# A change to a kernel

A Trainium2 kernel in Tile for eight cores. Each change is traced through the code before it is run; then its result is given, and at the end why.

## The inputs

From the reference program:

~~~python
kernel_name = 'mk_cond_seq_d1_seqx_r2_d9c5c8'
~~~

The reference program's inputs, by name, type and shape, before any split over the cores:

~~~text
x: bfloat16 [2, 2048, 512]
cond_1024: bfloat16 [2, 512]
L0_cond_Wc: bfloat16 [512, 3072]
L0_cond_bc: bfloat16 [3072]
L0_cond_Wq: bfloat16 [512, 512]
L0_cond_bq: bfloat16 [512]
L0_cond_Wk: bfloat16 [512, 512]
L0_cond_bk: bfloat16 [512]
L0_cond_Wv: bfloat16 [512, 512]
L0_cond_bv: bfloat16 [512]
L0_cond_Wo: bfloat16 [512, 512]
L0_cond_bo: bfloat16 [512]
L0_cond_W1: bfloat16 [512, 2048]
L0_cond_b1: bfloat16 [2048]
L0_cond_W2: bfloat16 [2048, 512]
L0_cond_b2: bfloat16 [512]
~~~

## The kernel

This version passes the check below.

~~~python
import contextlib
from concourse import bass, mybir
from concourse.libnrt import (
    TRN2_NUM_CORES_PER_NODE,
    PhysicalAddress,
    get_dma_mask_from_physical,
    logical_to_physical_core_id,
)
from concourse.kernels.custom_comms.operand import DstId, remote_transfer
BF = mybir.dt.bfloat16
F32 = mybir.dt.float32
ALU = mybir.AluOpType
AF = mybir.ActivationFunctionType
ET = mybir.EngineType
NODE = TRN2_NUM_CORES_PER_NODE
GROUPS = [list(range(8))]
S = 2048
H = 512
EPS = 1e-5
QB = 512
NQB = S // QB
NCH = 4
PSUM = bass.MemoryType.PSUM
def input_shard_spec():
    return {}
def _phys(arm, rank):
    node_id_4 = arm.node_id_4
    lg = arm.logical % NODE
    return logical_to_physical_core_id(lg - lg % 8 + rank, node_id_4 & 1, trn_type="TRN2")
def _pick(ps, pd, taken, n):
    free = get_dma_mask_from_physical(ps, pd) & ~taken
    mine = [e for e in range(16) if free >> e & 1][:n]
    assert len(mine) == n, (ps, pd, hex(free))
    return sum(1 << e for e in mine)
def kernel(tc, ins, outs):
    nc = tc.nc
    out = outs[0]
    ins = {k: v[(slice(None),) * len(v.shape)] for k, v in ins.items()}
    x = ins["x"].rearrange("b s f -> (b s) f")
    Wc, bc = ins["L0_cond_Wc"], ins["L0_cond_bc"]
    cond = ins["cond_1024"]
    Wq, Wk, Wv, Wo = (ins["L0_cond_W" + n] for n in "qkvo")
    bq, bk, bv, bo = (ins["L0_cond_b" + n] for n in "qkvo")
    W1, b1, W2, b2 = (ins["L0_cond_" + n] for n in ("W1", "b1", "W2", "b2"))
    pid = nc.sync.partition_id()
    bat = nc.sync.snap(pid // 4)
    grp = nc.sync.snap(pid % 4)
    es = contextlib.ExitStack()
    with es:
        es.enter_context(tc.manual_schedule(engines={ET.PE, ET.Activation, ET.SP, ET.DVE, ET.Pool}))
        cst = es.enter_context(tc.tile_pool(name="cst", bufs=1))
        sm = es.enter_context(tc.tile_pool(name="sm", bufs=6))
        pp = es.enter_context(tc.tile_pool(name="pp", bufs=6))
        yp = es.enter_context(tc.tile_pool(name="yp", bufs=2))
        ps_s = es.enter_context(tc.tile_pool(name="ps_s", bufs=3, space=PSUM))
        ps_a = es.enter_context(tc.tile_pool(name="ps_a", bufs=1, space=PSUM))
        ps_m = es.enter_context(tc.tile_pool(name="ps_m", bufs=1, space=PSUM))
        early = contextlib.ExitStack()
        def T(shape, dt, name):
            return cst.tile(shape, dt, name=name)
        def mm(o, l, r, a, z, **kw):
            nc.tensor.matmul(o, l, r, start=a, stop=z, **kw)
        def bank(shape, dt):
            return ps_m.tile(shape, dt, name="ps")
        kT = [T([128, 512], BF, f"kT{c}") for c in range(NCH)]
        kS = [T([128, 512], BF, f"kS{c}") for c in range(NCH)]
        qT = [T([128, 512], BF, f"qT{c}") for c in range(NCH)]
        qS = [T([128, 512], BF, f"qS{c}") for c in range(NCH)]
        va = [T([128, 4, 4, 33], BF, f"va{c}") for c in range(NCH)]
        xnT = [T([128, 4, 512], BF, f"xnT{c}") for c in range(NCH)]
        wcg = T([128, 4, 4 * H], BF, "wcg")
        wo = T([128, 4, H], BF, "wo")
        w1 = T([128, 4, 2048], BF, "w1")
        w2 = T([128, 16, H], BF, "w2")
        b1T = T([128, 16], BF, "b1T")
        bcT = T([128, 24], BF, "bcT")
        bcast = T([128, 4, H], BF, "bcast")
        xo = T([128, NQB, H], BF, "xo")
        gath = T([128, NQB, 8, H], BF, "gath")
        yall = T([128, NQB, 4, 128], BF, "yall")
        bqkv = T([128, 3], BF, "bqkv")
        wmk = T([128, 4, 192], BF, "wmk")
        wmq = T([128, 4, 192], BF, "wmq")
        wmv = T([128, 4, 128], BF, "wmv")
        cT = T([128, 4], BF, "cT")
        xs = early.enter_context(tc.tile_pool(name="xs", bufs=16))
        ea = early.enter_context(tc.tile_pool(name="ea", bufs=1))
        xw = early.enter_context(tc.tile_pool(name="xw", bufs=4))
        wca = ea.tile([128, 4, 1024], BF, name="wca")
        wqkv = [ea.tile([128, 4, 128], BF, name=f"w{n}") for n in "qkv"]
        Wcv = Wc.rearrange("(k p) n -> p k n", p=128)
        bcv = bc.rearrange("(j p) -> p j", p=128)
        nc.scalar.dma_start(out=wca[:, :, 0:512], in_=Wcv[:, :, 0:512])
        tiny = T([128, 1], F32, "tiny")
        nc.vector.memset(tiny[:], 0.0)
        nc.scalar.activation(tiny[:], tiny[:], AF.Exp)
        nc.scalar.dma_start(out=wca[:, :, 512:1024], in_=Wcv[:, :, 512:1024])
        xt = {}
        def load_x(t):
            xt[t] = xs.tile([128, H], BF, name="xx")
            nc.sync.dma_start(out=xt[t][:], in_=x[bass.ds(bat * S + t * 128, 128), :])
        def load_w(i, W):
            nc.sync.dma_start(out=wqkv[i][:], in_=W.rearrange("(k p) n -> p k n", p=128)[:, :, bass.ds(grp * 128, 128)])
        load_x(0)
        nc.sync.dma_start(out=cT[:], in_=cond[bass.ds(bat, 1), :].rearrange("o (k p) -> p (o k)", p=128))
        for t in range(1, 4):
            load_x(t)
        nc.sync.dma_start(out=bcT[:, 0:8], in_=bcv[:, 0:8])
        load_w(1, Wk)
        load_w(0, Wq)
        for i, bb in ((1, bk), (0, bq), (2, bv)):
            nc.sync.dma_start(out=bqkv[:, i:i + 1], in_=bb[bass.ds(grp * 128, 128)].unsqueeze(1))
        load_x(4)
        load_x(5)
        load_w(2, Wv)
        for t in range(6, 16):
            load_x(t)
        ident = T([128, 128], BF, "ident")
        nc.gpsimd.memset(ident[:], 0.0)
        nc.gpsimd.affine_select(out=ident[:], in_=ident[:], compare_op=ALU.not_equal, fill=1.0,
                                base=0, pattern=[[-1, 128]], channel_multiplier=1)
        mhalf = T([128, 4], F32, "mhalf")
        nc.gpsimd.memset(mhalf[:], -0.5)
        for c in range(NCH):
            nc.gpsimd.memset(va[c][:, :, :, 32:33], 1.0)
        warm = T([128, 512], BF, "warm")
        def warmup(n):
            ps = bank([128, 512], F32)
            for _ in range(n):
                mm(ps[:], warm[:, 0:128], warm[:], True, True)
        c6T = T([128, 24], F32, "c6T")
        def cond_cols(j0, j1, w, wo_):
            ps = bank([128, 512], F32)
            for j in range(j0, j1):
                for k in range(4):
                    mm(ps[:, j - j0:j - j0 + 1], w[:, k, j * 128 - wo_:(j + 1) * 128 - wo_], sT[:, k:k + 1], k == 0, k == 3)
            nc.vector.tensor_add(c6T[:, j0:j1], ps[:, 0:j1 - j0], bcT[:, j0:j1])
        def stats(src, mv):
            st = sm.tile([128, 6], F32, name="st")
            nc.vector.bn_stats(st[:], src)
            nc.vector.bn_aggr(mv, st[:])
        def rstd(mv, rs, n):
            ve = sm.tile([128, 4], F32, name="ve")
            nc.vector.tensor_scalar_add(ve[:, 0:n], mv, EPS)
            nc.gpsimd.tensor_tensor(rs, ve[:, 0:n], mhalf[:, 0:n], op=ALU.pow)
        xnt = {}
        lnp = {}
        def ln_stats(p):
            mv = sm.tile([128, 4, 2], F32, name="mv")
            rs = sm.tile([128, 4], F32, name="rs")
            for i in range(2):
                stats(xt[2 * p + i][:], mv[:, i])
            rstd(mv[:, 0:2, 1], rs[:, 0:2], 2)
            lnp[p] = mv, rs
        def ln_norm(p, e1):
            mv, rs = lnp[p]
            for i, eng in ((0, nc.vector), (1, e1)):
                xnt[2 * p + i] = xw.tile([128, H], BF, name="xn")
                eng.tensor_scalar(xnt[2 * p + i][:], xt[2 * p + i][:], mv[:, i, 0:1], rs[:, i:i + 1],
                                  op0=ALU.subtract, op1=ALU.mult)
        def transposes(pt, t0):
            for i in range(2):
                for k in range(4):
                    nc.tensor.transpose(pt[:, k, i * 128:(i + 1) * 128], xnt[t0 + i][:, k * 128:(k + 1) * 128], ident[:])
        nc.vector.memset(warm[:], 0.0)
        warmup(16)
        mv0 = sm.tile([128, 4, 2], F32, name="mv")
        rs0 = sm.tile([128, 4], F32, name="rs")
        lnp[0] = mv0, rs0
        stats(xt[0][:], mv0[:, 0])
        stats(xt[1][:], mv0[:, 1])
        rstd(mv0[:, 0:2, 1], rs0[:, 0:2], 2)
        ec = T([128, 4], F32, "ec")
        nc.scalar.activation(ec[:], cT[:], AF.Exp, scale=-1.0)
        nc.vector.tensor_scalar_add(ec[:], ec[:], 1.0)
        rc = T([128, 4], F32, "rc")
        nc.vector.reciprocal(rc[:], ec[:])
        sT = T([128, 4], BF, "sT")
        nc.vector.tensor_mul(sT[:], rc[:], cT[:])
        stats(xt[2][:], mv0[:, 2])
        ln_norm(0, nc.vector)
        stats(xt[3][:], mv0[:, 3])
        rstd(mv0[:, 2:4, 1], rs0[:, 2:4], 2)
        lnp[1] = mv0[:, 2:4], rs0[:, 2:4]
        pt0 = ps_s.tile([128, 2, 4, 256], BF, name="sp")
        transposes(pt0[:, 0], 0)
        nc.scalar.activation(xnT[0][:, :, 0:256], pt0[:, 0], AF.Copy)
        cond_cols(0, 8, wca, 0)
        sc1 = T([128, 4], F32, "sc1")
        nc.vector.tensor_scalar_add(sc1[:], c6T[:, 4:8], 1.0)
        shb = T([128, 4], BF, "shb")
        nc.vector.tensor_copy(shb[:], c6T[:, 0:4])
        ln_norm(1, nc.vector)
        transposes(pt0[:, 1], 2)
        warmup(3)
        psb = bank([128, 512], F32)
        for i in (1, 0, 2):
            for k in range(4):
                mm(psb[:, i:i + 1], wqkv[i][:, k], shb[:, k:k + 1], k == 0, k == 3)
        cqkv = T([128, 3], F32, "cqkv")
        for k in range(4):
            nc.scalar.activation(wmq[:, k, 0:128], wqkv[0][:, k], AF.Copy, scale=sc1[:, k:k + 1])
        for k in range(4):
            nc.vector.tensor_scalar_mul(wmk[:, k, 0:128], wqkv[1][:, k], sc1[:, k:k + 1])
        nc.vector.tensor_copy(xnT[0][:, :, 256:512], pt0[:, 1])
        nc.vector.tensor_add(cqkv[:], psb[:, 0:3], bqkv[:])
        for k in range(4):
            nc.gpsimd.tensor_scalar_mul(wmv[:, k], wqkv[2][:, k], sc1[:, k:k + 1])
        def proj(ps, w, o, c):
            for k in range(4):
                mm(ps, w[:, k, o:o + 128], xnT[c][:, k], k == 0, k == 3)
        warmup(3)
        pkq = ps_s.tile([128, 2, 512], F32, name="sp")
        proj(pkq[:, 0], wmk, 0, 0)
        proj(pkq[:, 1], wmq, 0, 0)
        ln_stats(2)
        nc.vector.tensor_scalar_add(kT[0][:], pkq[:, 0], cqkv[:, 1:2])
        nc.scalar.activation(qT[0][:], pkq[:, 1], AF.Identity, bias=cqkv[:, 0:1])
        nc.gpsimd.tensor_copy(wmq[:, :, 128:192], wmq[:, :, 0:64])
        nc.vector.tensor_copy(wmk[:, :, 128:192], wmk[:, :, 0:64])
        ln_norm(2, nc.vector)
        ln_stats(3)
        def v_proj(c):
            ps = bank([128, 4, 128], F32)
            for t in range(4):
                for k in range(4):
                    mm(ps[:, t], xnT[c][:, k, t * 128:(t + 1) * 128], wmv[:, k], k == 0, k == 3)
            nc.vector.tensor_copy(va[c][:, :, :, 0:32], ps[:].rearrange("p t (h d) -> p t h d", h=4))
        def chunk_T(c, h):
            pt = bank([128, 4, 256], BF)
            transposes(pt, c * 4 + 2 * h)
            nc.vector.tensor_copy(xnT[c][:, :, h * 256:(h + 1) * 256], pt[:])
        def dup(dst, src):
            nc.sync.dma_start(out=dst[64:128, :], in_=src[0:64, :])
            nc.sync.dma_start(out=dst[0:64, :], in_=src[64:128, :])
        def chunk_K(c):
            ps = bank([128, 512], F32)
            proj(ps[:], wmk, 0, c)
            nc.vector.tensor_scalar_add(kT[c][:], ps[:], cqkv[:, 1:2])
            dup(kS[c], kT[c])
        def chunk_Q(c):
            ps = bank([128, 512], F32)
            proj(ps[:], wmq, 0, c)
            nc.vector.tensor_scalar_add(qT[c][:], ps[:], cqkv[:, 0:1])
            dup(qS[c], qT[c])
        seq = [(0, pr, 4 * c + 2 * d, c == 0 and d == 0, d == 1, c) for c in range(4) for pr in range(2) for d in range(2)]
        seq += [(q, pr, 2 * d, d == 0, d == 7, None) for q in range(1, NQB) for pr in range(2) for d in range(8)]
        seq = [(q, pr, kt, kt == 0 or (c is not None and kt % 4 == 0), last, c) for q, pr, kt, _, last, c in seq]
        NIT = len(seq)
        slots = {}
        ptl = {}
        accs = {}
        accS = [T([128, 4, 2, 33], F32, f"accS{p}") for p in range(2)]
        ys = {}
        def qk(j):
            q, pr, kt, _, _, _ = seq[j]
            a = ps_s.tile([128, 2, 512], F32, name="sp")
            b = yield_slot = None
            slots[j] = [a, None]
            return a
        def qk_mm(tile_, q, pr, kt, odd, plain):
            own = (pr == 0) != odd or plain
            if plain:
                base = pr * 64
            else:
                base = 64 if odd else 0
            k_, q_ = (kT, qT) if own else (kS, qS)
            for h in range(2):
                r = base + h * 32
                mm(tile_[:, h], k_[kt // 4][r:r + 32, (kt % 4) * 128:(kt % 4 + 1) * 128], q_[q][r:r + 32, :], True, True,
                   tile_position=(r, 0))
        def emit_qk(j):
            q, pr, kt, _, _, _ = seq[j]
            plain = j == 0
            a = ps_s.tile([128, 2, 512], F32, name="sp")
            b = ps_s.tile([128, 2, 512], F32, name="sp")
            qk_mm(a, q, pr, kt, False, plain)
            qk_mm(b, q, pr, kt + 1, True, plain)
            slots[j] = [a, b]
        def emit_exp(j, i):
            p = pp.tile([128, 2, 512], BF, name="p")
            nc.scalar.activation(p[:], slots[j][i][:], AF.Exp, scale=1.0 / 32.0)
            ptl[j, i] = p
        def emit_pv(j):
            q, pr, kt0, first, last, c = seq[j]
            if first:
                accs[0] = ps_a.tile([128, 4, 2, 33], F32, name="acc")
            acc = accs[0]
            for i in range(2):
                kt = kt0 + i
                p = ptl.pop((j, i))
                for h in range(2):
                    for s in range(4):
                        mm(acc[:, s, h], p[:, h, s * 128:(s + 1) * 128], va[kt // 4][:, kt % 4, pr * 2 + h],
                           first and i == 0 and h == 0 and s == 0, last and i == 1, skip_group_check=True)
            if not last:
                return
            if q not in ys:
                ys[q] = yp.tile([128, 4, 4, 32], BF, name="y")
            y = ys[q]
            src = acc
            if c is not None:
                if c == 0:
                    nc.vector.tensor_copy(accS[pr][:], acc[:])
                else:
                    nc.vector.tensor_add(accS[pr][:], acc[:], accS[pr][:])
                if c < 3:
                    return
                src = accS[pr]
            rl = sm.tile([128, 4, 2, 1], F32, name="rl")
            nc.vector.reciprocal(rl[:], src[:, :, :, 32:33])
            nc.vector.tensor_mul(y[:, :, pr * 2:pr * 2 + 2], src[:, :, :, 0:32], rl[:].broadcast_to([128, 4, 2, 32]))
        st = {}
        def y_T(q):
            pt = bank([128, 4, 128], BF)
            for s in range(4):
                nc.tensor.transpose(pt[:, s], ys[q][:, s].rearrange("p h d -> p (h d)"), ident[:])
            yT = yp.tile([128, 4, 128], BF, name="yT")
            nc.vector.tensor_scalar_add(yT[:], pt[:], cqkv[:, 2:3])
            exchange(q, yT)
        def exchange(q, yT):
            tcc = st["cc"]
            arr = tcc.sems[q]
            for arm in tc.SwitchCoreId([ET.Pool], n=4 * NODE):
                rank = arm.logical % 8
                me = arm.pa.phys
                taken = 0
                trs = []
                for s in range(4):
                    pd = _phys(arm, rank // 4 * 4 + s)
                    m = _pick(me, pd, taken, 4)
                    taken |= m
                    pa = PhysicalAddress.from_phys(pd)
                    trs.append(remote_transfer(dst_ids=[DstId(rid=arm.pa.rid, pnc=pa.pnc)], dma_engine_mask=m,
                                               remote_sem=arr.sem, src=yT[:, s], dst=yall[:, q, rank % 4]))
                tcc.remote_dma_fused(trs)
            tcc.wait_inc(arr, 16, acquire=[yall[:, q]])
        def gather(q, ot):
            tcc = st["cc"]
            arr = tcc.sems[4 + q]
            for arm in tc.SwitchCoreId([ET.Pool], n=4 * NODE):
                rank = arm.logical % 8
                pd = _phys(arm, 0)
                m = _pick(arm.pa.phys, pd, 0, 8)
                pa = PhysicalAddress.from_phys(pd)
                tcc.remote_dma_fused([remote_transfer(dst_ids=[DstId(rid=arm.pa.rid, pnc=pa.pnc)], dma_engine_mask=m,
                                                      remote_sem=arr.sem, src=ot[:], dst=gath[:, q, rank])])
                if rank == 0 and q == NQB - 1:
                    tcc.wait_inc(arr, 64, acquire=[gath[:, q]])
            if q == NQB - 1:
                store(q)
        def gather_wait(q):
            for arm in tc.SwitchCoreId([ET.Pool], n=4 * NODE):
                if arm.logical % 8 == 0:
                    st["cc"].wait_inc(st["cc"].sems[4 + q], 64, acquire=[gath[:, q]])
            store(q)
        def store(q):
            for b in range(2):
                nc.sync.dma_start(out=out[b, q * QB:(q + 1) * QB, :].rearrange("(s p) f -> p s f", p=128),
                                  in_=gath[:, q, b * 4:b * 4 + 4])
        def mlp(q):
            d = {}
            wk = st["wk"]
            def wo_mm():
                ps = bank([128, 512], F32)
                for g in range(4):
                    mm(ps[:], yall[:, q, g], wo[:, g], g == 0, g == 3)
                x1 = d["x1"] = wk.tile([128, H], F32, name="x1")
                nc.vector.tensor_add(x1[:], ps[:], xo[:, q])
                mv = sm.tile([128, 4, 2], F32, name="mv")
                rs = sm.tile([128, 4], F32, name="rs")
                stats(x1[:], mv[:, 0])
                rstd(mv[:, 0:1, 1], rs[:, 0:1], 1)
                xn = d["xn"] = wk.tile([128, H], BF, name="xn2")
                nc.vector.tensor_scalar(xn[:], x1[:], mv[:, 0, 0:1], rs[:, 0:1], op0=ALU.subtract, op1=ALU.mult)
                nc.vector.tensor_add(x1[:], x1[:], gbias[:, 1])
            def tr():
                xn = d["xn"]
                pt = bank([128, 4, 128], BF)
                for k in range(4):
                    nc.tensor.transpose(pt[:, k], xn[:, k * 128:(k + 1) * 128], ident[:])
                xm = d["xm"] = wk.tile([128, 4, 128], BF, name="xm")
                for k in range(4):
                    nc.vector.tensor_scalar(xm[:, k], pt[:, k], st["sc2"][:, k:k + 1], c6T[:, 12 + k:13 + k],
                                            op0=ALU.mult, op1=ALU.add)
                d["hb"] = wk.tile([128, 16, 128], F32, name="hb")
            def w1_mm(m4, ph=None):
                ph = bank([128, 4, 128], F32) if ph is None else ph.rearrange("p (m t) -> p m t", m=4)
                for mmi in range(4):
                    m = m4 * 4 + mmi
                    for k in range(4):
                        mm(ph[:, mmi], w1[:, k, m * 128:(m + 1) * 128], d["xm"][:, k], k == 0, k == 3)
                nc.vector.tensor_tensor(d["hb"][:, m4 * 4:m4 * 4 + 4], ph[:],
                                        b1T[:, m4 * 4:m4 * 4 + 4].unsqueeze(2).broadcast_to([128, 4, 128]), op=ALU.add)
            def gelu(a, z):
                if "hT" not in d:
                    d["hT"] = wk.tile([128, 16, 128], BF, name="hT")
                nc.scalar.activation(d["hT"][:, a:z], d["hb"][:, a:z], AF.Gelu)
            def w2_mm(i, n):
                if i == 0:
                    d["po"] = bank([128, 512], F32)
                for m in range(16 * i // n, 16 * (i + 1) // n):
                    mm(d["po"][:], d["hT"][:, m], w2[:, m], m == 0, m == 15)
                if i == n - 1:
                    ot = wk.tile([128, H], BF, name="ot")
                    nc.vector.tensor_add(ot[:], d["po"][:], d["x1"][:])
                    gather(q, ot)
            return wo_mm, tr, w1_mm, gelu, w2_mm
        wl = {}
        def load_gates(i):
            if i == 0:
                for a in range(2):
                    nc.sync.dma_start(out=wcg[:, :, a * 1024:(a + 1) * 1024], in_=Wcv[:, :, 1024 + a * 1024:2048 + a * 1024])
                nc.sync.dma_start(out=bcT[:, 8:24], in_=bcv[:, 8:24])
                for i_, src in enumerate((bc[1024:1536], bc[2560:3072], bo, b2)):
                    nc.sync.dma_start(out=bcast[:, i_], in_=src.unsqueeze(0).broadcast_to([128, H]))
            else:
                nc.sync.dma_start(out=wo[:], in_=Wo.rearrange("(k p) n -> p k n", p=128))
                for a in range(2):
                    nc.sync.dma_start(out=w1[:, :, a * 1024:(a + 1) * 1024],
                                      in_=W1.rearrange("(k p) n -> p k n", p=128)[:, :, a * 1024:(a + 1) * 1024])
                for a in range(2):
                    nc.sync.dma_start(out=w2[:, a * 8:a * 8 + 8],
                                      in_=W2.rearrange("(k p) n -> p k n", p=128)[:, a * 8:a * 8 + 8])
                nc.sync.dma_start(out=b1T[:], in_=b1.rearrange("(j p) -> p j", p=128))
                for q in range(NQB):
                    nc.sync.dma_start(out=xo[:, q], in_=x[bass.ds(bat * S + q * QB + grp * 128, 128), :])
        gb = T([128, 2, H], BF, "gb")
        gbias = T([128, 2, H], BF, "gbias")
        sTb = T([128, 4, 128], BF, "sTb")
        nc.gpsimd.tensor_copy(sTb[:], sT[:].unsqueeze(2).broadcast_to([128, 4, 128]))
        def cond2():
            cond_cols(12, 20, wcg, 1024)
            sc2 = st["sc2"] = T([128, 4], F32, "sc2")
            nc.vector.tensor_scalar_add(sc2[:], c6T[:, 16:20], 1.0)
        def gate(i):
            c0 = (0, 1536)[i]
            ps = bank([128, 512], F32)
            for k in range(4):
                mm(ps[:], sTb[:, k], wcg[:, k, c0:c0 + H], k == 0, k == 3)
            nc.vector.tensor_add(gb[:, i], ps[:], bcast[:, i])
            nc.vector.tensor_mul(gbias[:, i], gb[:, i], bcast[:, 2 + i])
            if i == 0:
                for k in range(4):
                    nc.vector.tensor_mul(wo[:, k], wo[:, k], gb[:, 0])
                for q in range(NQB):
                    nc.vector.tensor_add(xo[:, q], xo[:, q], gbias[:, 0])
            else:
                for k in range(16):
                    nc.gpsimd.tensor_mul(w2[:, k], w2[:, k], gb[:, 1])
        forced = {}
        def at(it, fn, *a):
            forced.setdefault(it, []).append((fn, a))
        for c in range(1, NCH):
            b0 = 4 * (c - 1)
            at(b0, chunk_K, c)
            at(b0 + 1, v_proj, c)
            if c < 3:
                at(b0 + 2, chunk_T, c + 1, 0)
                at(b0 + 3, chunk_T, c + 1, 1)
        pend = []
        def bg(start, gap, cost, fn, *a):
            pend.append((start, gap, cost, fn, a))
        bg(8, 1, 0.6, cond2)
        bg(10, 1, 1.05, chunk_Q, 1)
        bg(11, 1, 1.05, gate, 0)
        bg(12, 1, 1.05, gate, 1)
        bg(13, 1, 1.05, chunk_Q, 2)
        bg(14, 1, 1.05, chunk_Q, 3)
        bg(17, 1, 0.3, y_T, 0)
        def open_late():
            early.close()
            st["wk"] = es.enter_context(tc.tile_pool(name="wk", bufs=2))
            st["cc"] = es.enter_context(tc.collective(replica_groups=GROUPS, shared_outs=[yall[:], gath[:]], sems=2 * NQB))
        ms = {}
        def add_mlp(q, start):
            def first():
                ms[q] = mlp(q)
                ms[q][0]()
            bg(start, 1, 1.05, first)
            bg(0, 3, 0.3, lambda: ms[q][1]())
            for m4 in range(4):
                bg(0, 2 if m4 == 0 else 1, 1.05, lambda m4=m4: ms[q][2](m4))
            if m4 == 3:
                bg(0, 1, 0.0, lambda: ms[q][3](0, 16))
                for i in range(4):
                    bg(0, 2 if i == 0 else 1, 1.05, lambda i=i: ms[q][4](i, 4))
        add_mlp(0, 21)
        bg(33, 1, 0.3, y_T, 1)
        add_mlp(1, 37)
        bg(49, 1, 0.3, y_T, 2)
        bg(0, 1, 0, gather_wait, 0)
        add_mlp(2, 53)
        at(60, gather_wait, 1)
        emit_qk(0)
        psw = ps_s.tile([128, 2, 512], F32, name="sp")
        proj(psw[:, 0], wmk, 64, 0)
        proj(psw[:, 1], wmq, 64, 0)
        swb = T([128, 2], F32, "swb")
        nc.sync.dma_start(out=swb[64:128, :], in_=cqkv[0:64, 0:2])
        nc.sync.dma_start(out=swb[0:64, :], in_=cqkv[64:128, 0:2])
        nc.vector.tensor_scalar_add(kS[0][:], psw[:, 0], swb[:, 1:2])
        nc.vector.tensor_scalar_add(qS[0][:], psw[:, 1], swb[:, 0:1])
        v_proj(0)
        ln_norm(3, nc.vector)
        chunk_T(1, 0)
        chunk_T(1, 1)
        ln_stats(4)
        after = {0: [(ln_norm, 4), (ln_stats, 5)], 1: [(ln_norm, 5)], 3: [(ln_stats, 6)], 4: [(ln_norm, 6), (ln_stats, 7)],
                 5: [(ln_norm, 7)]}
        def zero_gath(i):
            nc.gpsimd.memset(gath[:, i // 8, i % 8], 0.0)
        last_it = -10
        spent = 0.0
        for j in range(NIT + 1):
            if j < NIT:
                emit_exp(j, 0)
            if j + 1 < NIT:
                emit_qk(j + 1)
            if j < NIT:
                emit_exp(j, 1)
            if j >= 1:
                emit_pv(j - 1)
            for fn, a in forced.get(j, ()):
                fn(*a)
            for fn, p in after.get(j, ()):
                if fn is ln_norm:
                    fn(p, nc.gpsimd)
                else:
                    fn(p)
            if j == 4:
                load_gates(0)
            if j == 9:
                load_gates(1)
            if 7 <= j < 15:
                for i in range(4 * (j - 7), 4 * (j - 7) + 4):
                    zero_gath(i)
            if j == 15:
                open_late()
            spent = max(spent - 0.85, -0.9)
            while pend and j >= pend[0][0] and j - last_it >= pend[0][1] and spent < 0.3:
                _, _, cost, fn, a = pend.pop(0)
                fn(*a)
                last_it = j
                spent += cost
        y_T(3)
        for _, _, _, fn, a in pend:
            fn(*a)
        warmup(6)
        wo_mm, tr, w1_mm, gelu, w2_mm = mlp(3)
        wo_mm()
        gather_wait(2)
        warmup(10)
        tr()
        warmup(2)
        for m4 in range(4):
            w1_mm(m4, ps_s.tile([128, 2, 512], F32, name="sp")[:, 0])
        for m4 in range(4):
            gelu(m4 * 4, m4 * 4 + 4)
        w2_mm(0, 1)
~~~

## The check

Each version is built for the chip and then run in the instruction-level simulator with its race detector on. The run must end, and the outputs must be finite and agree with the reference within bounds. A version can fail by a data race, a semaphore race, a deadlock, NaN or inf, wrong values, a read of memory that it has not written, or a refusal by the build. The simulator fills memory that was never written with NaN and refuses most reads of bytes that still belong to an earlier tile. Tile gives a tile its slot at its first write; tiles of one tag take their slots in the order in which the code first writes them, while other ready work may be reordered; a deadlock over slots is found when the kernel is built.

## Change 1, to the kernel above

~~~diff
--- before.py
+++ after.py
@@ -79,8 +79,8 @@
         gath = T([128, NQB, 8, H], BF, "gath")
         yall = T([128, NQB, 4, 128], BF, "yall")
         bqkv = T([128, 3], BF, "bqkv")
-        wmk = T([128, 4, 192], BF, "wmk")
-        wmq = T([128, 4, 192], BF, "wmq")
+        wmk = T([128, 4, 128], BF, "wmk")
+        wmq = T([128, 4, 128], BF, "wmq")
         wmv = T([128, 4, 128], BF, "wmv")
         cT = T([128, 4], BF, "cT")
         xs = early.enter_context(tc.tile_pool(name="xs", bufs=16))
@@ -94,7 +94,6 @@
         tiny = T([128, 1], F32, "tiny")
         nc.vector.memset(tiny[:], 0.0)
         nc.scalar.activation(tiny[:], tiny[:], AF.Exp)
-        nc.scalar.dma_start(out=wca[:, :, 512:1024], in_=Wcv[:, :, 512:1024])
         xt = {}
         def load_x(t):
             xt[t] = xs.tile([128, H], BF, name="xx")
@@ -105,6 +104,7 @@
         nc.sync.dma_start(out=cT[:], in_=cond[bass.ds(bat, 1), :].rearrange("o (k p) -> p (o k)", p=128))
         for t in range(1, 4):
             load_x(t)
+        nc.sync.dma_start(out=wca[:, :, 512:1024], in_=Wcv[:, :, 512:1024])
         nc.sync.dma_start(out=bcT[:, 0:8], in_=bcv[:, 0:8])
         load_w(1, Wk)
         load_w(0, Wq)
@@ -124,8 +124,9 @@
         for c in range(NCH):
             nc.gpsimd.memset(va[c][:, :, :, 32:33], 1.0)
         warm = T([128, 512], BF, "warm")
+        wps = [ps_a.tile([128, 512], F32, name="acc")]
         def warmup(n):
-            ps = bank([128, 512], F32)
+            ps = wps[0]
             for _ in range(n):
                 mm(ps[:], warm[:, 0:128], warm[:], True, True)
         c6T = T([128, 24], F32, "c6T")
@@ -185,14 +186,15 @@
         pt0 = ps_s.tile([128, 2, 4, 256], BF, name="sp")
         transposes(pt0[:, 0], 0)
         nc.scalar.activation(xnT[0][:, :, 0:256], pt0[:, 0], AF.Copy)
+        warmup(4)
         cond_cols(0, 8, wca, 0)
         sc1 = T([128, 4], F32, "sc1")
         nc.vector.tensor_scalar_add(sc1[:], c6T[:, 4:8], 1.0)
         shb = T([128, 4], BF, "shb")
         nc.vector.tensor_copy(shb[:], c6T[:, 0:4])
         ln_norm(1, nc.vector)
+        warmup(2)
         transposes(pt0[:, 1], 2)
-        warmup(3)
         psb = bank([128, 512], F32)
         for i in (1, 0, 2):
             for k in range(4):
@@ -209,15 +211,13 @@
         def proj(ps, w, o, c):
             for k in range(4):
                 mm(ps, w[:, k, o:o + 128], xnT[c][:, k], k == 0, k == 3)
-        warmup(3)
+        warmup(4)
         pkq = ps_s.tile([128, 2, 512], F32, name="sp")
         proj(pkq[:, 0], wmk, 0, 0)
         proj(pkq[:, 1], wmq, 0, 0)
         ln_stats(2)
         nc.vector.tensor_scalar_add(kT[0][:], pkq[:, 0], cqkv[:, 1:2])
         nc.scalar.activation(qT[0][:], pkq[:, 1], AF.Identity, bias=cqkv[:, 0:1])
-        nc.gpsimd.tensor_copy(wmq[:, :, 128:192], wmq[:, :, 0:64])
-        nc.vector.tensor_copy(wmk[:, :, 128:192], wmk[:, :, 0:64])
         ln_norm(2, nc.vector)
         ln_stats(3)
         def v_proj(c):
@@ -238,6 +238,7 @@
             proj(ps[:], wmk, 0, c)
             nc.vector.tensor_scalar_add(kT[c][:], ps[:], cqkv[:, 1:2])
             dup(kS[c], kT[c])
+            load_gates(c)
         def chunk_Q(c):
             ps = bank([128, 512], F32)
             proj(ps[:], wmq, 0, c)
@@ -271,7 +272,7 @@
                    tile_position=(r, 0))
         def emit_qk(j):
             q, pr, kt, _, _, _ = seq[j]
-            plain = j == 0
+            plain = j < 4
             a = ps_s.tile([128, 2, 512], F32, name="sp")
             b = ps_s.tile([128, 2, 512], F32, name="sp")
             qk_mm(a, q, pr, kt, False, plain)
@@ -371,6 +372,9 @@
                 rs = sm.tile([128, 4], F32, name="rs")
                 stats(x1[:], mv[:, 0])
                 rstd(mv[:, 0:1, 1], rs[:, 0:1], 1)
+                d["mv"] = mv, rs
+            def norm2():
+                x1, (mv, rs) = d["x1"], d["mv"]
                 xn = d["xn"] = wk.tile([128, H], BF, name="xn2")
                 nc.vector.tensor_scalar(xn[:], x1[:], mv[:, 0, 0:1], rs[:, 0:1], op0=ALU.subtract, op1=ALU.mult)
                 nc.vector.tensor_add(x1[:], x1[:], gbias[:, 1])
@@ -405,26 +409,28 @@
                     ot = wk.tile([128, H], BF, name="ot")
                     nc.vector.tensor_add(ot[:], d["po"][:], d["x1"][:])
                     gather(q, ot)
-            return wo_mm, tr, w1_mm, gelu, w2_mm
+            return wo_mm, tr, w1_mm, gelu, w2_mm, norm2
         wl = {}
+        W1v = W1.rearrange("(k p) n -> p k n", p=128)
+        W2v = W2.rearrange("(k p) n -> p k n", p=128)
         def load_gates(i):
             if i == 0:
-                for a in range(2):
-                    nc.sync.dma_start(out=wcg[:, :, a * 1024:(a + 1) * 1024], in_=Wcv[:, :, 1024 + a * 1024:2048 + a * 1024])
+                nc.sync.dma_start(out=wcg[:, :, 0:1024], in_=Wcv[:, :, 1024:2048])
+            elif i == 1:
+                nc.sync.dma_start(out=wcg[:, :, 1024:2048], in_=Wcv[:, :, 2048:3072])
                 nc.sync.dma_start(out=bcT[:, 8:24], in_=bcv[:, 8:24])
                 for i_, src in enumerate((bc[1024:1536], bc[2560:3072], bo, b2)):
                     nc.sync.dma_start(out=bcast[:, i_], in_=src.unsqueeze(0).broadcast_to([128, H]))
+            elif i == 2:
+                nc.sync.dma_start(out=wo[:], in_=Wo.rearrange("(k p) n -> p k n", p=128))
+                nc.sync.dma_start(out=w1[:, :, 0:1024], in_=W1v[:, :, 0:1024])
             else:
-                nc.sync.dma_start(out=wo[:], in_=Wo.rearrange("(k p) n -> p k n", p=128))
-                for a in range(2):
-                    nc.sync.dma_start(out=w1[:, :, a * 1024:(a + 1) * 1024],
-                                      in_=W1.rearrange("(k p) n -> p k n", p=128)[:, :, a * 1024:(a + 1) * 1024])
-                for a in range(2):
-                    nc.sync.dma_start(out=w2[:, a * 8:a * 8 + 8],
-                                      in_=W2.rearrange("(k p) n -> p k n", p=128)[:, a * 8:a * 8 + 8])
-                nc.sync.dma_start(out=b1T[:], in_=b1.rearrange("(j p) -> p j", p=128))
                 for q in range(NQB):
                     nc.sync.dma_start(out=xo[:, q], in_=x[bass.ds(bat * S + q * QB + grp * 128, 128), :])
+                nc.sync.dma_start(out=b1T[:], in_=b1.rearrange("(j p) -> p j", p=128))
+                nc.sync.dma_start(out=w1[:, :, 1024:2048], in_=W1v[:, :, 1024:2048])
+                for a in range(2):
+                    nc.sync.dma_start(out=w2[:, a * 8:a * 8 + 8], in_=W2v[:, a * 8:a * 8 + 8])
         gb = T([128, 2, H], BF, "gb")
         gbias = T([128, 2, H], BF, "gbias")
         sTb = T([128, 4, 128], BF, "sTb")
@@ -446,18 +452,27 @@
                 for q in range(NQB):
                     nc.vector.tensor_add(xo[:, q], xo[:, q], gbias[:, 0])
             else:
-                for k in range(16):
-                    nc.gpsimd.tensor_mul(w2[:, k], w2[:, k], gb[:, 1])
+                pass
+        def scale_w2(a):
+            for k in range(4 * a, 4 * a + 4):
+                nc.vector.tensor_mul(w2[:, k], w2[:, k], gb[:, 1])
         forced = {}
         def at(it, fn, *a):
             forced.setdefault(it, []).append((fn, a))
-        for c in range(1, NCH):
-            b0 = 4 * (c - 1)
-            at(b0, chunk_K, c)
-            at(b0 + 1, v_proj, c)
-            if c < 3:
-                at(b0 + 2, chunk_T, c + 1, 0)
-                at(b0 + 3, chunk_T, c + 1, 1)
+        at(0, v_proj, 0)
+        at(0, chunk_T, 1, 0)
+        at(0, ln_norm, 3, nc.vector)
+        at(0, chunk_T, 1, 1)
+        at(1, chunk_K, 1)
+        at(2, v_proj, 1)
+        at(2, chunk_T, 2, 0)
+        at(3, chunk_T, 2, 1)
+        at(4, chunk_K, 2)
+        at(5, v_proj, 2)
+        at(6, chunk_T, 3, 0)
+        at(7, chunk_T, 3, 1)
+        at(8, chunk_K, 3)
+        at(9, v_proj, 3)
         pend = []
         def bg(start, gap, cost, fn, *a):
             pend.append((start, gap, cost, fn, a))
@@ -468,6 +483,8 @@
         bg(13, 1, 1.05, chunk_Q, 2)
         bg(14, 1, 1.05, chunk_Q, 3)
         bg(17, 1, 0.3, y_T, 0)
+        for a in range(4):
+            bg(18, 1, 0.0, scale_w2, a)
         def open_late():
             early.close()
             st["wk"] = es.enter_context(tc.tile_pool(name="wk", bufs=2))
@@ -478,7 +495,8 @@
                 ms[q] = mlp(q)
                 ms[q][0]()
             bg(start, 1, 1.05, first)
-            bg(0, 3, 0.3, lambda: ms[q][1]())
+            bg(0, 1, 0.0, lambda: ms[q][5]())
+            bg(0, 1, 0.3, lambda: ms[q][1]())
             for m4 in range(4):
                 bg(0, 2 if m4 == 0 else 1, 1.05, lambda m4=m4: ms[q][2](m4))
             if m4 == 3:
@@ -493,21 +511,11 @@
         add_mlp(2, 53)
         at(60, gather_wait, 1)
         emit_qk(0)
-        psw = ps_s.tile([128, 2, 512], F32, name="sp")
-        proj(psw[:, 0], wmk, 64, 0)
-        proj(psw[:, 1], wmq, 64, 0)
-        swb = T([128, 2], F32, "swb")
-        nc.sync.dma_start(out=swb[64:128, :], in_=cqkv[0:64, 0:2])
-        nc.sync.dma_start(out=swb[0:64, :], in_=cqkv[64:128, 0:2])
-        nc.vector.tensor_scalar_add(kS[0][:], psw[:, 0], swb[:, 1:2])
-        nc.vector.tensor_scalar_add(qS[0][:], psw[:, 1], swb[:, 0:1])
-        v_proj(0)
-        ln_norm(3, nc.vector)
-        chunk_T(1, 0)
-        chunk_T(1, 1)
-        ln_stats(4)
-        after = {0: [(ln_norm, 4), (ln_stats, 5)], 1: [(ln_norm, 5)], 3: [(ln_stats, 6)], 4: [(ln_norm, 6), (ln_stats, 7)],
-                 5: [(ln_norm, 7)]}
+        dup(kS[0], kT[0])
+        dup(qS[0], qT[0])
+        load_gates(0)
+        after = {0: [(ln_stats, 4)], 1: [(ln_norm, 4), (ln_stats, 5)], 2: [(ln_norm, 5)],
+                 3: [(ln_stats, 6)], 4: [(ln_norm, 6), (ln_stats, 7)], 5: [(ln_norm, 7)]}
         def zero_gath(i):
             nc.gpsimd.memset(gath[:, i // 8, i % 8], 0.0)
         last_it = -10
@@ -528,10 +536,6 @@
                     fn(p, nc.gpsimd)
                 else:
                     fn(p)
-            if j == 4:
-                load_gates(0)
-            if j == 9:
-                load_gates(1)
             if 7 <= j < 15:
                 for i in range(4 * (j - 7), 4 * (j - 7) + 4):
                     zero_gath(i)
@@ -546,9 +550,11 @@
         y_T(3)
         for _, _, _, fn, a in pend:
             fn(*a)
+        wps[0] = ps_a.tile([128, 512], F32, name="acc")
         warmup(6)
-        wo_mm, tr, w1_mm, gelu, w2_mm = mlp(3)
+        wo_mm, tr, w1_mm, gelu, w2_mm, norm2 = mlp(3)
         wo_mm()
+        norm2()
         gather_wait(2)
         warmup(10)
         tr()
~~~

### Trace

**Step 1. Hunks in order.**
- `wmk`, `wmq` shrink from 192 to 128 columns; the copies into 128:192 go.
- The second `wca` half moves from the scalar queue to the sync queue.
- `warmup` writes `wps[0]`, a `[128, 512]` F32 tile with tag "acc" in `ps_a` (bufs=1), not a "ps" tile; warmup counts and positions change.
- `chunk_K(c)` ends with `load_gates(c)`; `load_gates` splits into four parts, part 0 called before the loop.
- `plain = j < 4`.
- `wo_mm` loses its tail to `norm2`, entry 5 of the `mlp` tuple.
- `gate(1)` no longer scales `w2`; `scale_w2(a)` on DVE does, four `bg` entries with start 18.
- The `forced` and `after` tables are rewritten.
- `add_mlp` gains a `norm2` entry (gap 1); `tr` goes from gap 3 to gap 1.
- The `psw`/`swb` block goes; `dup(kS[0], kT[0])` and `dup(qS[0], qT[0])` replace it.
- The tail takes a second "acc" tile, and calls `norm2()`.

**Step 2. Does anything still read columns 128:192 of `wmk`/`wmq`?** The readers are `proj(..., 0, c)`, reading `w[:, k, 0:128]`. The offset-64 callers were the removed `psw` lines. The slice stays inside the tile.

**Step 3. `plain = j < 4`.** `seq[0..3]` is (0,0,0), (0,0,2), (0,1,0), (0,1,2), all chunk 0. With plain, `own` is true and `base = pr * 64`, so rows 0 or 64 plus 0/32 of `kT[0]`, `qT[0]` hold heads 2·pr+h. This matches `va[...][:, kt % 4, pr * 2 + h]`. j=4 is the first to read `qS[0]` and `kS[1]`. `emit_qk(4)` comes in trip 3; `dup(qS[0], ...)` precedes the loop and `chunk_K(1)` with its `dup` is in trip 1. Both writers come first in program order.

**Step 4. Order of the new `forced` table against readers.**
- `emit_pv(0)` is in trip 1; `at(0, v_proj, 0)` is in trip 0.
- `chunk_T(1, 0)` needs `xnt[4]`, `xnt[5]` from `ln_norm(2)`, before the loop. `chunk_T(1, 1)` follows `ln_norm(3)` in the same list.
- `chunk_T(2, 0)` in trip 2 needs `ln_norm(4)`, in `after[1]`; `chunk_T(2, 1)` in trip 3 needs `ln_norm(5)`, in `after[2]`.
- `chunk_T(3, 0)` and `(3, 1)` in trips 6 and 7 follow `after[4]` and `after[5]`.
- `chunk_K(2)` in trip 4 precedes `emit_qk(8)` in trip 7; `chunk_K(3)` in trip 8 precedes `emit_qk(12)` in trip 11.
- `v_proj(3)` in trip 9 precedes `emit_pv(12)` in trip 13.

Slots of "xn" (bufs=4): `ln_norm(5)` takes those of `xnt[6]`, `xnt[7]`, freed by `chunk_T(1, 1)` in trip 0. No cycle there.

**Step 5. "acc" slot.** The first `wps` tile is last written by `warmup(4)` before `pkq`; the first `accs[0]` write is in trip 1, later on PE. At the end the new tile is first written by `warmup(6)`, after `emit_pv(63)` and its DVE readers. Banks: `ps_s` 3×2, `ps_a` 1, `ps_m` 1, total 8. The switch fits, and `[128, 512]` F32 is one 2 KiB bank, the per-partition size the Trainium skill's PSUM page gives.

**Step 6. Loads and gates.** `load_gates(0)` precedes the loop, parts 1, 2, 3 come in trips 1, 4, 8. `cond2` can start in trip 8, after the forced list of that trip. `gate(0)` in trip 11 reads `wo` and `xo`, both traced by trip 8. `scale_w2` reads `gb[:, 1]`, written by `gate(1)` in trip 12. Every reader follows its writer.

**Step 7. The background list now has different timing; when does each entry run?** Every trip does `spent = max(spent - 0.85, -0.9)` and runs while `spent < 0.3`, start and gap hold. All work on "ps" shares one slot: `ps_m` has bufs=1.
- Trip 8 `cond2`, 10 `chunk_Q(1)`, 11 and 12 gates, 13 and 14 `chunk_Q`, spent 0.95. Trip 17 `y_T(0)`.
- Trips 18, 19, 20, 21: `scale_w2(0..3)`. `last_it` = 21, so `first` of mlp 0 is in 22.
- `norm2` 23, `tr` 24, `w1_mm` 26 to 29 (spent 0.15, 0.35, 0.55, 0.75), `gelu` 30, `w2_mm` 32 to 35.
- `y_T(1)` 36 (spent -0.1, then 0.2), `first` of mlp 1 in 37 (0.4), `norm2` 38, `tr` 39.
- `w1_mm` 41 to 44, `gelu` 45, `w2_mm` 47 to 50.
- `y_T(2)` 51, `gather_wait(0)` 52, `first` of mlp 2 in 53 (0.15), `norm2` 54, `tr` 55.
- `w1_mm` 57 to 60, `gelu` 61 (spent -0.1).
- `w2_mm(0, 4)` has gap 2: trip 63, spent -0.9 then 0.15. `w2_mm(1, 4)`: trip 64, spent -0.7 then 0.35.

`NIT` is 16 + 3·16 = 64 and the loop is `range(NIT + 1)`, so 64 is the last trip. `w2_mm(2, 4)` and `w2_mm(3, 4)` stay in `pend`.

**Step 8. What stands between the two halves of that accumulation?** After the loop: `y_T(3)` first, then `for _, _, _, fn, a in pend: fn(*a)`. In trip 63 `d["po"] = bank([128, 512], F32)` took the only "ps" slot. Matmuls m=0..7 have been issued into it. Its last accessors are m=8..15 and `nc.vector.tensor_add(ot[:], d["po"][:], d["x1"][:])`, all in `w2_mm(2)` and `w2_mm(3)`.

`y_T(3)` does `pt = bank([128, 4, 128], BF)` and writes it by `nc.tensor.transpose`. That first write needs the slot that `po` still holds. PE is in `manual_schedule(engines={ET.PE, ...})`, so the transposes precede m=8..15 on PE. The transposes wait for the release of `po`; the release waits for matmuls behind them on the same in-order queue. DVE has the same shape: the `yT` add precedes the `ot` add. The cycle is closed.

**Step 9. Did the version before have this cycle?** There `first` of mlp 0 was in 21 and `tr` had gap 3: `tr` 24, `w2_mm` 32 to 35, `y_T(1)` 36, `first` 37, `tr` 40, `w1_mm` 42 to 45, `gelu` 46, `w2_mm` 48 to 51, `y_T(2)` 52, `gather_wait` 53, `first` 54, `tr` 57, `w1_mm` 59 to 62, `gelu` 63. `w2_mm(0, 4)` with gap 2 would need trip 65, past the end. All four parts therefore ran after `y_T(3)`, and `po` was opened and closed without another "ps" tile inside. The change from gap 3 to 1+1 saves one trip per mlp; that moved the opening of `po` to trip 63.

**Step 10. Earlier `po` windows.** In 32 to 35 and 47 to 50 no other `bank` call runs: the forced list uses banks only up to trip 9, and `pend` is served in order. Only the last window is cut.

**Step 11. Remaining places.** The `mlp(3)` unpacking has six names and the tuple six entries; `norm2()` follows `wo_mm()`. `mv`/`rs` held across to `norm2` use one of six slots. These hold.

**Step 12. Weighing.** One fault was found, and it does not depend on timing: the trip numbers come from Python arithmetic while the kernel is traced. With `ps_m` at one slot and PE held in written order, the build should meet a slot cycle between `y_T(3)` and the `po` of mlp 2. The forecast is a deadlock found at build.

Verdict before the run: it deadlocks (chance of passing: 5 in 100).

### Result

The version deadlocked.

~~~text
concourse.bass_interp.DeadlockException: Deadlock detected!
Tile ps_5592 (needed by I-5593, InstMatmult from kernel.py::318) is waiting for a slot of tag 'ps' (without tag= or offset=, a tile's tag is its name) of pool 'ps_m' (bufs=1); all of that tag's slots are held by ps_5564.
If the tiles on a line above must be live at the same time, raise bufs= for their tag or give some of them another tag.
Core 0, ins I-5594, InstMatmult from kernel.py::318 deadlocked waiting for instruction I-5593, InstMatmult from kernel.py::318 to start in instruction I-5594
Core 0, ins I-5595, InstMatmult from kernel.py::318 deadlocked waiting for instruction I-5594, InstMatmult from kernel.py::318 to start in instruction I-5595
Core 0, ins I-5598, InstTensorScalarPtr from kernel.py::320 deadlocked waiting for instruction I-5593, InstMatmult from kernel.py::318 to complete in instruction I-5598
Core 0, ins I-5598, InstTensorScalarPtr from kernel.py::320 deadlocked waiting for instruction I-5594, InstMatmult from kernel.py::318 to complete in instruction I-5598
Core 0, ins I-5598, InstTensorScalarPtr from kernel.py::320 deadlocked waiting for instruction 
~~~

## Trying a fix

Step 8 found it. ps_5592, needed by I-5593 at line 318, is likely y_T(3)'s `pt`; ps_5564, holding the one slot of tag 'ps' (bufs=1), is likely the half-filled `d["po"]` of mlp 2. I-5598, line 320, is then the `yT` add.

~~~diff
--- before.py
+++ after.py
@@ -548,7 +548,7 @@
                 last_it = j
                 spent += cost
-        y_T(3)
         for _, _, _, fn, a in pend:
             fn(*a)
+        y_T(3)
         wps[0] = ps_a.tile([128, 512], F32, name="acc")
         warmup(6)
~~~

The two `w2_mm` parts left in `pend` now finish `po` before `y_T(3)` asks for its slot, on PE and DVE alike. No tile or bank is added. On Pool `gather(2)` now precedes `exchange(3)`; neither needs the other, they use different semaphores, and `yall[:, 3]` is still sent before `mlp(3)` reads it. The remaining risk is a race that the deadlock hid, in the rewritten loads or transfers; the steps traced show none. Chance of passing: 88 in 100.

The patched version passed the check.

The run confirms that draining `pend` before `y_T(3)` ends the slot cycle, and it shows no second fault; the patched version was not run on a chip. The patch cures the fault and keeps all of change 1. It gives up issuing the transposes and `exchange(3)` ahead of the last two `w2_mm` parts and `gather(2)`, so that exchange can no longer overlap those parts. Step 10 leaves no other `po` window to mend.

## Why change 1 failed

The deciding rule is that a one-slot tag serves its tiles in the order of their first writes, as stated under "The check", and passes on only after the last use of the tile that holds it. `bufs=1` stands in the code, and `manual_schedule` keeps PE and DVE in written order. Before the change the lines were protected because no `po` was open when `y_T(3)` was called.

On a chip. The build stops while the instructions are being ordered, so no program exists and nothing reaches a chip.

The trace in hindsight. The forecast was right, and steps 7 and 8 decided it. The recount agrees, also with the trips that step 9 gives for the older version. The deciding steps 7 and 8 hold, and the message fits them: it names two tiles of tag 'ps', the one slot held by the earlier. It gives no variable names, so that these are `po` of mlp 2 and `pt` of `y_T(3)` is inferred; the pass after the two calls were exchanged bears it out. The pass of the patched version also bears out, in the simulator, the orders closed in steps 2 to 6 and 11.

To carry over. When gaps or entries of a background list change, recount every trip and the code after the loop. Check whether a tile whose uses are split over several entries is still open when another call takes a tile of the same tag with no free slot, and whether the remaining uses stand behind that call on an engine kept in written order.
